# A change to a kernel

A Trainium2 kernel in raw Bass. Each change is traced through the code before it is run; then its result is given, and at the end why.

## The inputs

From the reference program:

~~~python
kernel_name = 'mk_audio_tower_d1_tok_audfeat512_r4_3da636'
_drawn_inputs = setup_inputs
def setup_inputs(seed: int=0):
    np.random.seed(seed)
    _w = jnp.asarray
    def _rec_inputs():
        import jax
        import jax.numpy as jnp
        _rk = jax.random.key(seed)
        x = -0.000392918 + 0.999932 * jax.random.normal(jax.random.fold_in(_rk, 1), (64, 125, 128), jnp.float32)
        return x
    x = _rec_inputs()
    def _L0_tok_setup():
        import jax, jax.numpy as jnp
        import numpy as np
        from jax import lax
        B, T, D = (32, 256, 128)
        UNITS, WINDOW = (128, 3)
        key = jax.random.key(seed)
        k1, k2 = jax.random.split(key)
        x = jax.random.normal(k1, (B, T, D), dtype=jnp.float32)
        kernel = jax.random.normal(k2, (WINDOW, D, UNITS * 3), dtype=jnp.float32) * 0.05
        return {'x': x, 'kernel': kernel}
    _L0_tok_all = _L0_tok_setup()
    _L0_tok_in = {k: v for k, v in _L0_tok_all.items() if k in ('kernel',)}
    del _L0_tok_all
    def _L0_attn_setup():
        import jax, jax.numpy as jnp
        import numpy as np
        BATCH, SEQ, CH, ORDER = (4, 2048, 128, 64)
        def _rtf_kernel(A, B, L):
            C = A.shape[0]
            a = jnp.concatenate([jnp.ones((C, 1), A.dtype), A], axis=-1)
            a_f = jnp.fft.rfft(a, n=L, axis=-1)
            b_f = jnp.fft.rfft(B, n=L, axis=-1)
            return jnp.fft.irfft(b_f / a_f, n=L, axis=-1)
        key = jax.random.key(seed)
        k1, k2, k3 = jax.random.split(key, 3)
        x = jax.random.normal(k1, (BATCH, SEQ, CH), dtype=jnp.float32)
        A = 0.01 * jax.random.normal(k2, (CH, ORDER), dtype=jnp.float32)
        B = 0.01 * jax.random.normal(k3, (CH, ORDER), dtype=jnp.float32)
        h0 = jnp.zeros((1,), dtype=jnp.float32)
        return {'x': x, 'A': A, 'B': B, 'h0': h0}
    _L0_attn_all = _L0_attn_setup()
    _L0_attn_in = {k: v for k, v in _L0_attn_all.items() if k in ('A', 'B', 'h0')}
    del _L0_attn_all
    def _L0_ffn_setup():
        import jax, jax.numpy as jnp
        import numpy as np
        TOP_K = 2
        key = jax.random.key(seed)
        k1, k2, k3, k4 = jax.random.split(key, 4)
        B, S, D, F, E = (4, 128, 128, 512, 16)
        hidden_states = jax.random.normal(k1, (B, S, D), dtype=jnp.float32)
        gate_weight = jax.random.normal(k2, (E, D), dtype=jnp.float32) * 0.02
        w1 = jax.random.normal(k3, (E, F, D), dtype=jnp.float32) * 0.02
        w2 = jax.random.normal(k4, (E, D, F), dtype=jnp.float32) * 0.02
        return {'hidden_states': hidden_states, 'gate_weight': gate_weight, 'w1': w1, 'w2': w2}
    _L0_ffn_all = _L0_ffn_setup()
    _L0_ffn_in = {k: v for k, v in _L0_ffn_all.items() if k in ('gate_weight', 'w1', 'w2')}
    del _L0_ffn_all
    return {'x': x, 'L0_tok_kernel': _L0_tok_in['kernel'], 'L0_attn_A': _L0_attn_in['A'], 'L0_attn_B': _L0_attn_in['B'], 'L0_attn_h0': _L0_attn_in['h0'], 'L0_ffn_gate_weight': _L0_ffn_in['gate_weight'], 'L0_ffn_w1': _L0_ffn_in['w1'], 'L0_ffn_w2': _L0_ffn_in['w2']}
def setup_inputs(seed=0):
    import zlib
    import numpy as np
    out = dict(_drawn_inputs(seed))
    spreads = {}
    factors = {'L0_attn_A': 5.213}
    for name, (base, spread) in spreads.items():
        noise = np.random.default_rng([zlib.crc32(name.encode()), seed]).standard_normal(out[name].shape)
        drawn = base * np.exp(spread * noise) if base else spread * noise
        out[name] = jnp.asarray(drawn.astype(out[name].dtype))
    for name, factor in factors.items():
        out[name] = (out[name] * factor).astype(out[name].dtype)
    return out
~~~

## The kernel

This version passes the check below. Parts that the changes do not touch are left out, as marked.

~~~python
from contextlib import ExitStack
import numpy as np
import concourse.bass as bass
from concourse import mybir
FP32 = mybir.dt.float32
FP32R = mybir.dt.float32r
BF16 = mybir.dt.bfloat16
I32 = mybir.dt.int32
ALU = mybir.AluOpType
ACT = mybir.ActivationFunctionType
AX = mybir.AxisListType
B, TIN, D = 64, 125, 128
WIN = 3
T = TIN - WIN + 1
ORDER = 64
NF = T // 2 + 1
E, FF = 16, 512
EPS = 1e-5
CB = 4
# ... lines 20 to 32 left out
HB = 8
NHB = B // HB
QB = 16
# ... lines 36 to 43 stand in the diff
UNROLL = 24
GG = 3
GSLOTS = 8
GBUF = GG * GSLOTS
QA = 2
REGS = 6
NA = -(-(2 * QA * QB * T - E * (SLOT - 1)) // SLOT) // REGS * REGS
NB = NT - NA
# ... lines 52 to 54 left out
OG = 4
ON_ACT = 16
PER_Q = ON_ACT // OG
# ... lines 58 to 103 left out
def build(nc, x, wconv, fa, fb, h0, gate, w1, w2, dft, idft, route, match, out, kpad, table):
# ... lines 105 to 109 left out
    def sem(name):
        return ctx.enter_context(nc.semaphore(name))
    with ctx:
# ... lines 113 to 117 left out
        H = sb("H", [128, B, D])
        XN = sb("XN", [128, B, D])
# ... lines 120 to 128 left out
        def carve(*dims, dt=FP32):
            n = int(np.prod(dims))
            words = n if dt != BF16 else (n + 1) // 2
            part = arena[:, used[0]:used[0] + words]
            used[0] += words
            assert used[0] <= ARENA, used[0]
            if dt != FP32:
                part = part.bitcast(dt)[:, 0:n]
            if len(dims) == 2:
                part = part.rearrange("p (a b) -> p a b", a=dims[0])
            if len(dims) == 3:
                part = part.rearrange("p (a b c) -> p a b c", a=dims[0], b=dims[1])
# ... lines 141 to 151 left out
        x2T = carve(2, 4, T)
# ... lines 153 to 155 left out
        mm2 = carve(3, B)
        ve2 = carve(B)
        rs2 = carve(B)
# ... lines 159 to 170 left out
        at = used[0]
# ... lines 172 to 195 left out
        at = E * FF
# ... lines 197 to 207 left out
        mx = gl0[:, 0:2 * B].rearrange("p (n b) -> p n b", n=2)
        wgt = gl1[:, 0:3 * B].rearrange("p (n b) -> p n b", n=3)
# ... lines 210 to 217 left out
        ident = sb("ident", [128, 128])
# ... lines 219 to 237 left out
        oneb = sb("oneb", [128, 128], BF16)
# ... lines 239 to 249 left out
        P = [pb(f"P{n}") for n in range(8)]
        PG, PX, PH, PR, PW = P[0:3], P[3], (P[4], P[5]), P[5:7], P[7]
        PK = (P[4], P[7], P[7], P[7])
        PT = P[4]
        PRT = P[5]
        XP = (P[0], P[1], P[2], P[3], P[6], P[7])
# ... lines 256 to 263 stand in the diff
                MATCH_AT[q, a], at_ring = at_ring, at_ring + 1
        for m in range(12, E):
            W1_AT[m], at_ring = at_ring, at_ring + 1
# ... lines 267 to 321 left out
        ve2_ready = sem("ve2_ready")
        rstd2 = sem("rstd2")
# ... lines 324 to 329 stand in the diff
        diff_ready = sem("diff_ready")
        wgt_ready = sem("wgt_ready")
        onehot = sem("onehot")
        bits_ready = sem("bits_ready")
        ring_read = sem("ring_read")
        ring_mm = sem("ring_mm")
# ... lines 336 to 342 left out
        eid_mm = sem("eid_mm")
        eid_ready = sem("eid_ready")
# ... lines 345 to 364 left out
        xr = x.rearrange("(n b) t d -> n t b d", b=CB)
        w1r = w1.rearrange("e (q p) d -> p e q d", p=128)
# ... lines 367 to 373 stand in the diff
        def row_of(n):
            return XN[:, n] if n < UNROLLED else rows[(n - UNROLLED) % GBUF]
# ... lines 376 to 378 left out
        def store(queue, n):
            queue.wait_ge(mixed, n + 1)
            for lo, hi in ((0, SPLIT), (SPLIT, T)):
                queue.dma_start(ov[lo:hi, 4 * n:4 * n + 4], H[lo:hi, 4 * n:4 * n + 4]).then_inc(out_done, 16)
        block = ctx.enter_context(nc.Block())
        @block.sync
        def _(sp):
            def load_x(c):
                for lo, hi in ((0, SPLIT), (SPLIT, TIN)):
                    sp.dma_start(xin[lo:hi, c % XBUF], xr[c, lo:hi]).then_inc(x_in[c % XBUF], 16)
            wr = wconv.rearrange("w d n -> d w n")
            def load_wk(g):
                sp.dma_start(wk[:, :, g * D:(g + 1) * D], wr[:, :, g * D:(g + 1) * D]).then_inc(wk_in[g], 16)
# ... lines 392 to 396 left out
            sp.dma_start(ab[:, 0], fa).then_inc(ab_in, 16)
            sp.dma_start(ab[:, 1], fb).then_inc(ab_in, 16)
            sp.dma_start(dft_sb[:], dft).then_inc(ab_in, 16)
            sp.dma_start(idft_sb[:], idft).then_inc(ab_in, 16)
            sp.dma_start(h0c[:], bass.AP(h0.tensor, 0, [[0, 128], [1, 1]])).then_inc(ab_in, 16)
            sp.dma_start(gate_in[:], gate).then_inc(ab_in, 16)
            for n in range(2, XBUF):
                load_x(n)
            sp.dma_start(route_sb[:], route).then_inc(const_in, 16)
            sp.dma_start(match_in[:], match).then_inc(const_in, 16)
            sp.wait_ge(pool_const, 1)
            sp.dma_start(table[0:TROW, :], zero[:, 0:D]).then_inc(zero_out, 16)
            sp.dma_start(bass.AP(table.tensor, (TROW + T) * D, [[TROW * D, B], [1, (TROW - T) * D]]),
                         zero[0:B, 0:(TROW - T) * D]).then_inc(zero_out, 16)
            def load_piece(q):
                if q >= 2:
                    sp.wait_ge(hank_ready, q - 1)
                sp.dma_start(stage[:, q % 2], hankel(q)).then_inc(stage_in[q % 2], 16)
            for c in range(2, NCH):
                if c + 2 < NCH:
                    sp.wait_ge(x_transposed, c + 3 - XBUF)
                    load_x(c + 2)
                if c == HLAG:
                    sp.wait_ge(kpad_out, 16)
# ... lines 421 to 425 left out
            sp.wait_ge(conv_mm, HRES * HP // CG)
            sp.dma_start(w1raw[:, E // 2:E], w1r[:, E // 2:E]).then_inc(w1_in[0], 16)
            sp.wait_ge(conv_mm, NCG)
            sp.dma_start(w1raw[:, 0:E // 2], w1r[:, 0:E // 2]).then_inc(w1_in[1], 16)
            tv = table[TROW:, :].rearrange("(b t) d -> t b d", t=TROW)[0:T]
            def write_table(g):
# ... lines 432 to 437 stand in the diff
            def clear(m, lo, hi):
                sp.wait_ge(ring_mm, W1_AT[m] + 1)
                sp.dma_start(esum[:, lo * FF:hi * FF],
                             bass.AP(table.tensor, 0, [[0, 128], [1, (hi - lo) * FF]])).then_inc(esum_zero, 16)
            for g in range(QA):
                write_table(g)
            sp.wait_ge(zero_out, 32)
# ... lines 445 to 453 stand in the diff
                store(sp, n)
            sp.wait_ge(out_done, 4 * NHB * 16)
        @block.gpsimd
        def _(pool):
            pool.memset(onef[:], 1.0)
            pool.memset(oneb[:], 1.0)
# ... lines 460 to 464 left out
            pool.affine_select(out=ident[:], in_=onef[:], compare_op=ALU.is_equal, fill=0.0, base=0,
# ... lines 466 to 490 left out
            nc.gpsimd.tensor_scalar(cmat[:], ident[:], 1.0 / D, None, ALU.subtract).then_inc(pool_const, 1)
            same8 = same_in.unsqueeze(1).to_broadcast([128, 8, E])
            pool.wait_ge(const_in, 32)
            nc.gpsimd.tensor_scalar(matchb[:], match_in[:], 1.0, None, ALU.mult).then_inc(match_ok, 1)
# ... lines 495 to 504 left out
            nc.gpsimd.tensor_scalar(rankb[:], rank_in, 1.0, None, ALU.mult).then_inc(pool_const, 1)
            def rstd_of(g):
                pool.wait_ge(ve2_ready, g + 1)
                qb = slice(g * QB, (g + 1) * QB)
                nc.gpsimd.tensor_tensor(rs2[0:T, qb], ve2[0:T, qb], mhalf[0:T], ALU.pow).then_inc(rstd2, 1)
# ... lines 510 to 533 left out
            pool.wait_ge(table_out[0], 2 * QA * 16)
            pool.wait_ge(zero_out, 32)
            for g, (first, count) in enumerate(GROUPS):
                if g >= EARLY_GROUPS:
                    pool.wait_ge(group_mm, g - (GSLOTS if g >= EARLY_GROUPS + GSLOTS else EARLY_GROUPS) + 1)
                for n in range(first, first + count):
                    if n == QA * QB:
                        pool.wait_ge(table_out[1], 2 * (NQ - QA) * 16)
# ... lines 542 to 549 left out
            for i, e in enumerate(in_parts):
# ... lines 551 to 553 left out
                nc.gpsimd.tensor_tensor(suml[:, i % 2], esum[:, e * FF:(e + 1) * FF], sumh[:, i % 2].bitcast(FP32),
                                        ALU.subtract).then_inc(sum_low, 1)
        @block.tensor
        def _(pe):
            def x_transposes(c, k, nth):
                pe.wait_ge(x_in[k], 32 * (nth + 1))
# ... lines 560 to 564 left out
            def gate_products(g, k, wpart, xpart, place):
                for w in range(WIN):
                    mm = nc.tensor.matmul(PG[g][:, 0:NV], wpart[:, w, g * D:(g + 1) * D], xpart[:, k, w:w + NV],
                                          start=(place == 0 and w == 0), stop=(place == 2 and w == WIN - 1))
                return mm
            def gates(c, k):
                pe.wait_ge(xl_ready, c + 1)
                for g in range(3):
# ... lines 573 to 575 left out
                    for place, (wpart, xpart) in enumerate(((wh, xh), (wh, xl), (wl, xh))):
                        mm = gate_products(g, k, wpart, xpart, place)
                    mm.then_inc(gate_mm, 1)
# ... lines 579 to 584 stand in the diff
                    pe.wait_ge(H_ready, c - 1)
                for q in range(CB):
                    mm = nc.tensor.transpose(PH[k][0:T, q * D:(q + 1) * D], hT[:, k, q * T:(q + 1) * T], ident[:])
                mm.then_inc(h_transposed, 1)
            def w1_transposes(m):
                e = (m + E // 2) % E
                pe.wait_ge(w1_in[m // (E // 2)], 16)
                pe.wait_ge(ring_read, W1_AT[m] - 1)
                for q in range(4):
# ... lines 594 to 610 stand in the diff
            def counts_behind(q, lo, hi):
                if lo == 0:
                    pe.wait_ge(count_ready, q)
# ... lines 614 to 616 left out
                for c in range(lo, hi):
                    nc.tensor.matmul(PK[q][0:T, :], spread(c, T), samef[:].unsqueeze(1).to_broadcast([128, 4, 128]),
                                     start=(c == 0), stop=False)
# ... lines 620 to 625 stand in the diff
                                          start=True, stop=True)
                mm.then_inc(count_mm, 1)
                nc.tensor.matmul(bank[0:T, :], trib[0:T, 0:T], mask[0:T, q].unsqueeze(1).to_broadcast([T, 2, QW]),
                                 start=(q == 0), stop=False)
                pe.wait_ge(count_ready, q + 1)
                for h in range(2):
                    nc.tensor.matmul(both[:, :, h * 128:(h + 1) * 128], spread(2 * q + h, T),
                                     befb[:].unsqueeze(1).to_broadcast([128, 2, 128]), start=False, stop=False)
                nc.tensor.matmul(both[:, :, 128:256], spread(2 * q, T),
                                 samef[:].unsqueeze(1).to_broadcast([128, 2, 128]), start=False, stop=False)
                nc.tensor.matmul(bank[0:T, :], identb[0:T, 0:T], OH[0:T, q].rearrange("p k b e -> p (k b e)"),
                                 start=False, stop=True).then_inc(rank_mm, 1)
                base = P[q][:, 4:6]
                nc.tensor.matmul(base, oneb[0:1, :], biasb[0:1, :], start=True, stop=False)
                for c in range(2 * q):
                    nc.tensor.matmul(base, samef[:], spread(c, 2), start=False, stop=False)
                nc.tensor.matmul(P[q][:, 5:6], samef[:], cntP[:, 2 * q:2 * q + 1], start=False, stop=False)
                nc.tensor.matmul(base, befb[:], cntP[:, 2 * q:2 * q + 2], start=False, stop=True).then_inc(base_mm, 1)
# ... lines 644 to 649 stand in the diff
                        pe.wait_ge(ring_read, MATCH_AT[q, n // OG] + 1)
                    b, k = n // 2, n % 2
                    mm = nc.tensor.matmul(P[q][:, QW + b * E:QW + (b + 1) * E], ohl[q % 2][0:T, n],
                                          OHc[0:T, q % 2, k * QW + b * E:k * QW + (b + 1) * E], start=(k == 0),
# ... lines 654 to 667 stand in the diff
                                     start=True, stop=True).then_inc(ring_mm, 1)
# ... lines 669 to 674 stand in the diff
                mm.then_inc(VT_mm, 1)
            pe.wait_ge(pool_const, 1)
# ... lines 677 to 746 left out
            def totals(nth, chunks):
                for c in range(chunks):
# ... lines 749 to 754 stand in the diff
                pe.wait_ge(ends_ready, nth)
# ... lines 756 to 761 stand in the diff
                        mm = nc.tensor.matmul(bank[:, 0:HBs.shape[-1]], part[:, c], HBs[:, k, c],
                                              start=(c == 0 and k == 0), stop=(c == chunks - 1 and k == 1))
                mm.then_inc(code_mm, 1)
            def g_transposes(g, landed, sources):
# ... lines 766 to 768 left out
                for j, src in enumerate(sources):
                    mm = nc.tensor.transpose(PT[:, j * SLOT:(j + 1) * SLOT], src, ident[:])
# ... lines 771 to 783 left out
            def load_experts(parity, block):
                pe.load(words[parity], eid[0:1, bass.ds(block, 1)])
            def expert(n, bank, stat, k, signal):
# ... lines 787 to 790 left out
                elif n == 4:
                    pe.wait_ge(ring_read, MATCH_AT[NQ - 1, PER_Q - 1] + 1)
# ... lines 793 to 798 left out
            def expert_of(n):
                if n % REGS == 0 and n + REGS < NT:
                    if n + 2 * REGS > NA:
                        pe.wait_ge(eid_ready, 2)
                    load_experts((n // REGS + 1) % 2, n // REGS + 1)
                g = next(i for i, (first, count) in enumerate(GROUPS) if first <= n < first + count)
                pe.wait_ge(GT_ready, g + 1)
# ... lines 806 to 828 stand in the diff
            pick_transposes(0)
            matches(1)
            picks(1)
            pick_transposes(1)
# ... lines 833 to 850 stand in the diff
            for c in range(NCHUNK):
                nc.tensor.matmul(count_at, spread(c, 128), samef[:, 0:E], start=(c == 0), stop=(c == NCHUNK - 1))
            totals(2, NCHUNK)
# ... lines 854 to 866 stand in the diff
                if n % GG == 0:
                    transposes_of(n // GG + 1)
                expert_of(n)
                if n in RT_AT:
                    pe.wait_ge(R_ready, 1)
                    h = RT_AT.index(n)
                    if h == 0:
                        pe.wait_ge(ring_read, MATCH_AT[NQ - 1, PER_Q - 1] + 1)
                    else:
                        pe.wait_ge(RT_low, h)
                    for k in range(4):
                        b = (4 * h + k) * HB
                        mm = nc.tensor.transpose(PRT[:, k * T:(k + 1) * T],
                                                 L[0:T, b:b + HB].rearrange("p b e -> p (b e)"), ident[0:T, 0:T])
                    mm.then_inc(RT_mm, 1)
            with pe.Fori(0, PASSES) as i:
                for j in range(GSLOTS):
# ... lines 884 to 891 left out
                    for k in range(GG):
                        at = j * GG + k
# ... lines 894 to 907 left out
            for e in range(E):
# ... lines 909 to 913 left out
                else:
# ... lines 915 to 917 left out
                    nc.tensor.matmul(P[e % 4][:, :], oner[:], suml[:, k], start=False, stop=True).then_inc(hsum_mm, 1)
# ... lines 919 to 938 left out
        def _(act):
# ... lines 940 to 948 left out
            def copy_xT(c, k, first):
# ... lines 950 to 952 left out
                nc.scalar.copy(xh[:, k], PX[:, 0:XW]).then_inc(xh_ready, 1)
# ... lines 954 to 958 left out
            def copy_w1T(m):
                e = (m + E // 2) % E
                act.wait_ge(ring_mm, W1_AT[m] + 1)
                if m == 0:
                    act.wait_ge(zero_out, 32)
                    act.wait_ge(match_ok, 1)
                nc.scalar.copy(w1T[:, e * FF:(e + 1) * FF], PR[W1_AT[m] % 2][:, :]).then_inc(ring_read, 1)
            def filters(q, k, nth):
                act.wait_ge(stage_in[k], 16 * (nth + 1))
# ... lines 968 to 971 left out
                nc.scalar.copy(dst, stage[:, k, :, ::-1]).then_inc(hank_ready, 1)
# ... lines 973 to 978 left out
            nc.scalar.copy(abT[:].rearrange("p a c -> p (a c)"), PW[0:ORDER, 0:256]).then_inc(filt_ev, 1)
# ... lines 980 to 1015 left out
            nc.scalar.copy(gateT[:, 0:E], PW[:, 0:E]).then_inc(gateT_ready, 1)
            def norm2(b):
                g = b // QB
                act.wait_ge(nmr_ready, g + 1)
                a = nc.scalar.activation(XN[0:T, b], H[0:T, b], ACT.Identity, bias=nmr[0:T, b:b + 1],
                                         scale=rs2[0:T, b:b + 1])
# ... lines 1022 to 1031 stand in the diff
                    act.wait_ge(const_in, 32)
                if q >= 2:
                    act.wait_ge(pick_mm, q - 1)
                nc.scalar.mul(OHc[0:T, q % 2], OH[0:T, q].rearrange("p k b e -> p (k b e)"),
                              code_t[0:T]).then_inc(OHc_ready, 1)
            def copy_V(q):
# ... lines 1038 to 1040 left out
                nc.scalar.copy(Vs[:], P[q][:, QW:2 * QW]).then_inc(V_ready, 1)
            def copy_bits(q):
                act.wait_ge(bits_mm, q + 1)
                if q >= 1:
                    act.wait_ge(ring_mm, MATCH_AT[q - 1, PER_Q - 1] + 1)
                nc.scalar.copy(bitsT[:], PK[q][:, 0:T]).then_inc(bitsT_ready, 1)
            def low_onehots(q):
                if q >= 2:
                    act.wait_ge(pick_mm, q - 1)
                for a in range(PER_Q):
                    act.wait_ge(ring_mm, MATCH_AT[q, a] + 1)
                    nc.scalar.activation(ohl[q % 2][0:T, a * OG:(a + 1) * OG].rearrange("p n s -> p (n s)"),
                                         PR[MATCH_AT[q, a] % 2][0:T, :], ACT.Relu,
                                         bias=below[0:T]).then_inc(ring_read, 1)
            for n in range(7):
                copy_x2T(n)
            for n in range(7, 12):
# ... lines 1058 to 1079 stand in the diff
            def copy_GT(g, bank):
                act.wait_ge(group_mm, g + 1)
                copy_PT(bank, GG)
# ... lines 1083 to 1088 left out
            def silus_past(g):
                copy_of(g + 1)
                for n in range(GROUPS[g - 1][0] + 1 if g else 0, GROUPS[g][0] + 1):
                    silu_of(n)
                    if n in RT_AT:
                        h = RT_AT.index(n)
# ... lines 1095 to 1119 stand in the diff
            nc.scalar.activation(wgt[0:T, 2], wgt[0:T, 0], ACT.Sigmoid, scale=-1.0).then_inc(wgt_ready, 1)
            for g in range(UNROLLED // GG):
                silus_past(g)
# ... lines 1123 to 1128 left out
            def last_copy(nth):
                act.wait_ge(last_transposed, nth)
                copy_PT((TRIPLES + nth) % 2, 1)
# ... lines 1132 to 1141 left out
            for i, e in enumerate(in_parts):
                if i >= 2:
                    act.wait_ge(hsum_mm, in_parts[i - 2] + 1)
                nc.scalar.copy(sumh[:, i % 2], esum[:, e * FF:(e + 1) * FF]).then_inc(sum_high, 1)
            act.wait_ge(y_transposed, 1)
            for b in range(HB):
                nc.scalar.mul(yh[:, b], P[4][:, 0:128], bmask[:, b:b + 1]).then_inc(yh_ready, 1)
# ... lines 1149 to 1151 left out
        def _(dve):
            v = nc.vector
            def moments(st, m, ve, done, count, ready):
# ... lines 1155 to 1160 left out
                v.tensor_scalar(m[:, 2], m[:, 2], 1.0 / D, EPS, ALU.mult, ALU.add).then_inc(done, 1)
                dve.wait_ge(done, count + 2)
                v.tensor_scalar(m[:, 0], m[:, 0], 0.5, None, ALU.mult).then_inc(done, 1)
                v.tensor_tensor(ve, m[:, 1], m[:, 2], ALU.add).then_inc(ready, 1)
            def cell_sums(c, k):
                v.scalar_tensor_tensor(out=cc[:, k], in0=fg[:, k], scalar=-1.0, in1=zg[:, k],
                                       op0=ALU.add, op1=ALU.mult).then_inc(cell_step, 1)
# ... lines 1168 to 1170 left out
                v.tensor_tensor_scan(cc[:, k], fg[:, k], cc[:, k], 0.0, ALU.mult, ALU.subtract).then_inc(cell_step, 1)
            def cell_out(c, k):
# ... lines 1173 to 1175 left out
                v.tensor_tensor(hT[:, k], cc[:, k], og[:, k], ALU.mult).then_inc(h_ready, 1)
# ... lines 1177 to 1180 left out
            def H_of(c, q):
                at = c * CB + q
# ... lines 1183 to 1194 left out
            def norm(c, k):
                dve.wait_ge(rstd1, c + 1)
                for q in range(CB):
                    at = c * CB + q
# ... lines 1199 to 1202 left out
            def low_part(c, k):
                dve.wait_ge(xh_ready, c + 1)
                v.tensor_tensor(xl[:, k], PX[:, 0:XW], xh[:, k].bitcast(FP32), ALU.subtract).then_inc(xl_ready, 1)
            for g in range(3):
# ... lines 1207 to 1212 left out
                v.tensor_tensor(wl[:, :, n], wk[:, :, n], wh[:, :, n].bitcast(FP32), ALU.subtract).then_inc(wsplit, 1)
# ... lines 1214 to 1288 left out
            def bn(b):
                a = v.bn_stats(st2[0:T, b], H[0:T, b])
                if b % QB == QB - 1:
                    a.then_inc(bn2, 1)
            def moments2(g):
                qb = slice(g * QB, (g + 1) * QB)
                st, m = st2[0:T, qb], mm2[0:T, :, qb]
                dve.wait_ge(bn2, 3 * g + 1)
                v.tensor_tensor(m[:, 1], st[:, :, 1], st[:, :, 4], ALU.subtract)
                v.tensor_tensor(m[:, 2], st[:, :, 2], st[:, :, 5], ALU.add)
                v.tensor_tensor(m[:, 0], st[:, :, 1], st[:, :, 4], ALU.add).then_inc(bn2, 1)
                dve.wait_ge(bn2, 3 * g + 2)
                v.scalar_tensor_tensor(out=m[:, 1], in0=m[:, 1], scalar=0.25, in1=m[:, 1], op0=ALU.mult, op1=ALU.mult)
                v.tensor_scalar(m[:, 0], m[:, 0], 0.5, None, ALU.mult)
                v.tensor_scalar(m[:, 2], m[:, 2], 1.0 / D, EPS, ALU.mult, ALU.add).then_inc(bn2, 1)
                dve.wait_ge(bn2, 3 * g + 3)
                v.tensor_tensor(ve2[0:T, qb], m[:, 1], m[:, 2], ALU.add).then_inc(ve2_ready, 1)
            def shift(g):
                dve.wait_ge(rstd2, g + 1)
                qb = slice(g * QB, (g + 1) * QB)
                v.scalar_tensor_tensor(out=nmr[0:T, qb], in0=mm2[0:T, 0, qb], scalar=-1.0, in1=rs2[0:T, qb],
                                       op0=ALU.mult, op1=ALU.mult).then_inc(nmr_ready, 1)
# ... lines 1311 to 1315 left out
            def top2(q, between):
                def then(ins, i):
                    rs[0] += 1
                    ins.then_inc(route_step, 1)
                    between(i)
                    dve.wait_ge(route_step, rs[0])
                def each(part):
                    return part.unsqueeze(2).to_broadcast([T, QB, E])
                rk = rankb[0:T].unsqueeze(1).to_broadcast([T, QB, E])
                qb = slice(q * QB, (q + 1) * QB)
                given = P[q][0:T, 0:QW].rearrange("p (b e) -> p b e", b=QB)
                rest = LW[0:T, q % 2]
                dve.wait_ge(logits_mm, 4 * q + 4)
                for k, src in enumerate((given, rest)):
                    pick, best, first = OH[0:T, q, k], mx[0:T, k, qb], firstb[0:T, k]
                    then(v.tensor_reduce(best, src, AX.X, ALU.max), 6 * k)
                    then(v.tensor_tensor(pick, src, each(best), ALU.is_equal), 6 * k + 1)
                    then(v.tensor_tensor(pick, pick, rk, ALU.mult), 6 * k + 2)
                    then(v.tensor_reduce(first, pick, AX.X, ALU.max), 6 * k + 3)
                    a = v.tensor_tensor(pick, rk, each(first), ALU.is_equal)
                    then(a, 6 * k + 4)
                    if k == 0:
                        then(v.scalar_tensor_tensor(out=rest, in0=pick, scalar=NEG, in1=given, op0=ALU.mult,
                                                    op1=ALU.add), 5)
                both = mask[0:T, q].rearrange("p (b e) -> p b e", b=QB)
                v.tensor_tensor(both, OH[0:T, q, 0], OH[0:T, q, 1], ALU.add).then_inc(mask_ready, 1)
            def counts(q):
                dve.wait_ge(count_mm, q + 1)
                v.tensor_copy(cntP[:, 2 * q:2 * q + 2], P[q][:, 0:2]).then_inc(count_ready, 1)
# ... lines 1345 to 1374 left out
            def placed(q):
                dve.wait_ge(VT_mm, q + 1)
                for h in range(2):
                    c = 2 * q + h
                    src = P[q][:, h * 128:(h + 1) * 128]
                    v.scalar_tensor_tensor(out=VTa[:, c], in0=iotb[:, 0:128], scalar=Rlo[:, c:c + 1], in1=src,
                                           op0=ALU.is_ge, op1=ALU.mult)
                    v.scalar_tensor_tensor(out=VTb[:, c], in0=iotb[:, 0:128], scalar=Rlo[:, c:c + 1], in1=src,
                                           op0=ALU.is_lt, op1=ALU.mult).then_inc(VT_ready, 1)
            def nothing(i):
                pass
            dve.wait_ge(pool_const, 4)
            for b in range(2 * QB):
                bn(b)
                if b == QB - 1:
                    moments2(0)
            moments2(1)
            def more_stats(g):
                def between(i):
                    lo = g * QB + (4 * i + 2) // 3
# ... lines 1395 to 1403 stand in the diff
                step(v.tensor_scalar(tiles_i[:, 1:2], tiles_i[:, 0:1], 7, None, ALU.arith_shift_right))
                if nth == 1:
                    v.tensor_copy(tiles_f[:, 0:1], tiles_i[:, 1:2])
                    v.tensor_copy(tilesb[:, 0:1], tiles_i[:, 1:2]).then_inc(tiles_ready, 1)
                else:
                    step(v.tensor_copy(tiles_f[:, 1:2], tiles_i[:, 1:2]))
                    v.tensor_tensor(tilesb[:, 1:2], tiles_f[:, 1:2], taken[:], ALU.subtract).then_inc(tiles_ready, 1)
            def tile_ends(n):
                v.scalar_tensor_tensor(out=ends[:, 0:n], in0=iotb[0:E - 1, 0:n], scalar=tend[0:E - 1, 0:1],
                                       in1=pow16[0:E - 1, 0:n], op0=ALU.is_ge, op1=ALU.mult).then_inc(ends_ready, 1)
# ... lines 1414 to 1431 left out
            def tile_onehots(HBs, c):
                n = HBs.shape[-1]
                for k in range(2):
                    v.tensor_scalar(HBs[:, k, c], iotb[:, 0:n], RX[:, k, c:c + 1], code_b[:, c:c + 1],
                                    ALU.is_equal, ALU.mult).then_inc(HB_ready, 1)
            def experts_of_tiles(nth, lo, n):
                dve.wait_ge(eid_mm, nth)
                word = slice(lo // REGS, (lo + n) // REGS)
                step(v.tensor_reduce(eidf[0:1, word], eid_at[nth - 1].rearrange("p (n k) -> p n k", k=REGS), AX.X, ALU.add))
                v.tensor_copy(eid[0:1, word], eidf[0:1, word]).then_inc(eid_ready, 1)
            def index_list(nth, bank, lo, n):
                dve.wait_ge(code_mm, nth)
                at = idx[:, lo:lo + n]
                step(v.tensor_scalar(at, bank[:, 0:n].bitcast(I32), 16, None, ALU.arith_shift_right))
                v.tensor_scalar(at, at, float((127 - EXPO - 1) * TROW), own_row, ALU.subtract, ALU.max).then_inc(idx_ready, 1)
            words = [dve.alloc_register(f"dve_experts{k}") for k in range(2)]
            place = dve.alloc_register("dve_place")
            def load_experts(parity, block):
                dve.load(words[parity], eid[0:1, bass.ds(block, 1)])
            def accumulate(n, bank, k):
# ... lines 1452 to 1457 left out
                at = esum[:, bass.ds(first, FF)]
                v.tensor_tensor(at, at, bank[:, :], ALU.add).then_inc(esum_step, 1)
            def add_tile(n):
                if n == 0:
                    dve.wait_ge(esum_zero, 64)
                if n % REGS == 0 and n + REGS < NT:
                    if n + 2 * REGS > NA:
                        dve.wait_ge(eid_ready, 2)
# ... lines 1466 to 1478 left out
            places_in_list(2 * QA, ALU.is_ge)
            low_onehots(1, 0)
            low_onehots(1, 1)
            for c in range(2 * QA):
                tile_onehots(HBA, c)
            placed(0)
            placed(1)
            index_list(1, P[4], 0, NA)
            tile_ends(NA)
            top2(2, more_stats(2))
            for b in range(2 * QB + (4 * 11 + 2) // 3, 3 * QB):
                bn(b)
# ... lines 1491 to 1498 stand in the diff
                if i in (7, 9):
# ... lines 1500 to 1530 stand in the diff
            for n in range(16):
                add_tile(n)
            dve.wait_ge(wgt_ready, 1)
            dve.wait_ge(pick_mm, NQ)
            by_quarter = [a[0:T].rearrange("p (q b) e -> p q b e", q=NQ) for a in (L, Ltmp)]
            for k, dst in enumerate(by_quarter):
                w = wgt[0:T, 1 + k].rearrange("p (q b) -> p q b", q=NQ).unsqueeze(3).to_broadcast([T, NQ, QB, E])
                step(v.tensor_tensor(dst, OH[0:T, :, k], w, ALU.mult))
                add_tile(16 + k)
            v.tensor_tensor(L[0:T], L[0:T], Ltmp[0:T], ALU.add).then_inc(R_ready, 1)
            for n in range(18, UNROLLED):
                add_tile(n)
                if n in RT_AT:
                    h = RT_AT.index(n)
                    dve.wait_ge(RT_high, h + 1)
                    v.tensor_tensor(xl[:, h, 0:4 * T], PRT[:, 0:4 * T], xh[:, h, 0:4 * T].bitcast(FP32),
                                    ALU.subtract).then_inc(RT_low, 1)
# ... lines 1548 to 1555 left out
            for e in range(E):
# ... lines 1557 to 1559 left out
                v.tensor_tensor_reduce(out=junk[e % 2], in0=w2_sb[:, e], in1=P[e % 4][:, :], scale=1.0, scalar=0.0,
                                       op0=ALU.mult, op1=ALU.add, accum_out=y[:, e:e + 1]).then_inc(y_step, 1)
            dve.wait_ge(y_step, E)
            v.tensor_tensor(yrep[:], y.unsqueeze(1).to_broadcast([128, HB, E]),
                            small[:, 1].unsqueeze(1).to_broadcast([128, HB, E]), ALU.mult).then_inc(y_step, 1)
# ... lines 1565 to 1571 left out
            for n in range(2 * NHB):
                dve.wait_ge(mix_mm, n + 1)
                hv = H[0:T, 4 * n:4 * (n + 1)].rearrange("p b c -> p (b c)")
                v.tensor_tensor(hv, P[n % 4][0:T, :], hv, ALU.add).then_inc(mixed, 1)
# ... lines 1576 to 1594 left out
~~~

## The check

Each version is built for the chip and then run in the instruction-level simulator with its race detector on. The run must end, and the outputs must be finite and agree with the reference within bounds. A version can fail by a data race, a semaphore race, a deadlock, NaN or inf, wrong values, a read of memory that it has not written, or a refusal by the build. The simulator fills memory that was never written with NaN and refuses most reads of bytes that still belong to an earlier tile. The race detector takes semaphore waits and drains, with what follows from them, as order. Queue order serves between TensorE's matmuls and transposes, except in the row-tile case below; on another engine it does not order a compute instruction's write after an earlier compute instruction's read, whatever the distance. It also counts as data races, when nothing orders them, two engines on one PSUM bank and 32-partition quadrant, reads included; two matmuls from different row tiles of one tiling mode into one bank and quadrant; and two Pool instructions in which different Q7 cores both read or both write the same 16 partitions, the cores being counted from each operand's start partition. A wait on an engine's compute instruction covers its earlier compute instructions. Most reads of SBUF or PSUM bytes last written under another tensor's name are refused, padding included.

## Change 1, to the kernel above

~~~diff
--- before.py
+++ after.py
@@ -36,8 +36,10 @@
 NQ = B // QB
 QW = QB * E
 NORM_POOL = (8, 8, 0, 0)
-NORM_ACT = [list(range(q * QB, (q + 1) * QB - NORM_POOL[q])) for q in range(NQ)]
+NORM_DVE = (0, 0, 0, 6)
+NORM_ACT = [list(range(q * QB, (q + 1) * QB - NORM_POOL[q] - NORM_DVE[q])) for q in range(NQ)]
 NCHUNK = 2 * NQ
+X2_FIRST = 13
 SLOT = 128
 NTOK = B * T
 NT = (2 * NTOK + E * (SLOT - 1)) // SLOT
@@ -256,8 +258,12 @@
         total_at, base_at, count_at = P[2][:, 400:401], P[2][:, 402:403], P[2][:, 384:384 + E]
         eid_at = (P[0][0:1, 408:408 + NA], P[2][0:1, 408:408 + NB])
         W1_AT, MATCH_AT = {}, {}
-        at_ring = 2 * NHB
-        for part, q in ((range(0, 2), 0), ((), 1), (range(2, 10), 2), (range(10, 12), 3)):
+        X2_AT = list(range(X2_FIRST))
+        at_ring = X2_FIRST
+        for part, q in (((), 0), ((), 1), (range(0, 10), 2), (range(10, 12), 3)):
+            if q == 2:
+                X2_AT += range(at_ring, at_ring + 2 * NHB - X2_FIRST)
+                at_ring += 2 * NHB - X2_FIRST
             for m in part:
                 W1_AT[m], at_ring = at_ring, at_ring + 1
             for a in range(PER_Q):
@@ -324,6 +330,7 @@
         nmr_ready = sem("nmr_ready")
         xn2_act = sem("xn2_act")
         xn2_pool = sem("xn2_pool")
+        xn2_dve = sem("xn2_dve")
         logits_mm = sem("logits_mm")
         route_step = sem("route_step")
         mask_ready = sem("mask_ready")
@@ -367,7 +374,7 @@
         FILT_LAST = 12
         W1_FIRST = 12
         RT_AT = (23, 26)
-        RSTD_AT = (8, 18)
+        RSTD_AT = (7, 19)
         in_parts = list(range(3, E, 2))
         def expert_bank(n):
             return XP[n % len(XP)]
@@ -432,6 +439,8 @@
                 sp.wait_ge(xn2_act, g + 1)
                 if NORM_POOL[g]:
                     sp.wait_ge(xn2_pool, g + 1)
+                if NORM_DVE[g]:
+                    sp.wait_ge(xn2_dve, 1)
                 for lo, hi in ((0, SPLIT), (SPLIT, T)):
                     sp.dma_start(tv[lo:hi, g * QB:(g + 1) * QB],
                                  XN[lo:hi, g * QB:(g + 1) * QB]).then_inc(table_out[g // QA], 16)
@@ -445,9 +454,9 @@
             clear(7, 8, 16)
             write_table(2)
             clear(11, 0, 4)
-            write_table(3)
             clear(13, 4, 6)
             clear(15, 6, 8)
+            write_table(3)
             sp.wait_ge(group_mm, EARLY_GROUPS)
             sp.dma_start(w2_sb, w2.rearrange("e d f -> d e f")).then_inc(w2_in, 16)
             for n in range(0, 2 * NHB, 2):
@@ -579,6 +588,11 @@
             def keep_warm(bank, n):
                 for _ in range(n):
                     nc.tensor.matmul(bank[:, 0:128], onef[:], onef[:], start=True, stop=True)
+            def stay_warm(n, wide=False):
+                place = P[1][:, :] if wide else P[3][:, 256:512]
+                cols = oneb[:].unsqueeze(1).to_broadcast([128, 4 if wide else 2, 128])
+                for _ in range(n):
+                    nc.tensor.matmul(place, oneb[:], cols, start=True, stop=True)
             def h_transposes(c, k, first):
                 pe.wait_ge(h_ready, c + 1)
                 if not first:
@@ -594,17 +608,18 @@
                     mm = nc.tensor.transpose(PR[W1_AT[m] % 2][:, q * 128:(q + 1) * 128], w1raw[:, e, q], ident[:])
                 mm.then_inc(ring_mm, 1)
             def logits(n):
-                pe.wait_ge(ring_read, n + 1)
+                pe.wait_ge(ring_read, X2_AT[n] + 1)
                 bank, at = P[n // 4], (n % 4) * 64
                 for q in range(4):
                     mm = nc.tensor.matmul(bank[0:T, at + q * E:at + q * E + WARM], x2T[:, n % 2, q], gateT[:, 0:WARM],
                                           start=True, stop=True)
                 mm.then_inc(logits_mm, 1)
             def x2_transposes(n):
-                if n >= 2:
-                    pe.wait_ge(ring_read, n - 1)
+                at = X2_AT[n]
+                if at >= 2:
+                    pe.wait_ge(ring_read, at - 1)
                 for q in range(4):
-                    mm = nc.tensor.transpose(PR[n % 2][:, q * T:(q + 1) * T], H[0:T, 4 * n + q], ident[0:T, 0:T])
+                    mm = nc.tensor.transpose(PR[at % 2][:, q * T:(q + 1) * T], H[0:T, 4 * n + q], ident[0:T, 0:T])
                 mm.then_inc(ring_mm, 1)
             def spread(c, n):
                 return cntP[:, c:c + 1].to_broadcast([128, n])
@@ -620,6 +635,7 @@
             def ranks(q):
                 bank = PK[q]
                 both = bank[0:T, :].rearrange("p (k n) -> p k n", k=2)
+                stay_warm((0, 4, 2, 1)[q], q >= 2)
                 pe.wait_ge(mask_ready, q + 1)
                 for h in range(2):
                     mm = nc.tensor.matmul(P[q][:, h:h + 1], mask[0:T, q, h * 128:(h + 1) * 128], oneb[0:T, 0:1],
@@ -644,6 +660,8 @@
             def picks(q):
                 pe.wait_ge(OHc_ready, q + 1)
                 for n in range(2 * QB):
+                    if n == ON_ACT - OG:
+                        stay_warm(3 if q < 2 else 1, q >= 2)
                     if n >= ON_ACT:
                         pe.wait_ge(onehot, q * ((2 * QB - ON_ACT) // OB) + (n - ON_ACT) // OB + 1)
                     else:
@@ -654,14 +672,20 @@
                                           stop=(k == 1))
                 mm.then_inc(pick_mm, 1)
             def bit_transposes(q):
+                stay_warm((5, 6, 8, 4)[q], q >= 2)
                 pe.wait_ge(bits_ready, q + 1)
                 if q >= 1:
                     pe.wait_ge(bitsT_ready, q)
                 nc.tensor.transpose(PK[q][:, 0:T], bits_f[0:T], ident[0:T, 0:T]).then_inc(bits_mm, 1)
             def matches(q):
+                stay_warm((4, 3, 1, 5)[q], q >= 2)
                 pe.wait_ge(bitsT_ready, q + 1)
                 for a in range(PER_Q):
                     at = MATCH_AT[q, a]
+                    if a == 2 and q == 0:
+                        tile_base(1)
+                    if a == 2 and q != 2:
+                        stay_warm(3 if q == 3 else 5, q == 3)
                     pe.wait_ge(ring_read, at - 1)
                     part = slice(a * OG * BITS, (a + 1) * OG * BITS)
                     nc.tensor.matmul(PR[at % 2][0:T, :], bitsT[part, :], matchb[part, :],
@@ -669,6 +693,7 @@
                     if q == 2 and a >= 1:
                         counts_behind(3, 2 * (a - 1), 2 * a)
             def pick_transposes(q):
+                stay_warm(2 if q >= 2 else 4, q >= 2)
                 pe.wait_ge(V_ready, q + 1)
                 for h in range(2):
                     mm = nc.tensor.transpose(P[q][:, h * 128:(h + 1) * 128], Vs[:, h * 128:(h + 1) * 128], ident[:])
@@ -749,6 +774,8 @@
                     mm = nc.tensor.matmul(total_at, samef[:], cntP[:, c:c + 1], start=(c == 0), stop=(c == chunks - 1))
                 mm.then_inc(total_mm, 1)
             def tile_base(nth):
+                if nth == 2:
+                    stay_warm(4, True)
                 pe.wait_ge(tiles_ready, nth)
                 nc.tensor.matmul(base_at, befe[:], tilesb[:, nth - 1:nth], start=True, stop=True).then_inc(tile_base_mm, 1)
             def tile_experts(nth, n):
@@ -756,6 +783,8 @@
                 nc.tensor.matmul(eid_at[nth - 1], onef[0:E - 1, 0:1], ends[:, 0:n], start=True, stop=True).then_inc(eid_mm, 1)
             def codes(nth, bank, HBs, chunks, before):
                 for c in range(chunks):
+                    if c >= chunks - 2:
+                        stay_warm((2 if c == chunks - 2 else 1) * (2 if nth == 1 else 1), nth == 2)
                     pe.wait_ge(VT_ready, c + 1)
                     for k, part in enumerate((VTa, VTb)):
                         pe.wait_ge(HB_ready, before + 2 * c + k + 1)
@@ -806,23 +835,19 @@
                 j = n - GROUPS[g][0]
                 signal = last_mm if n >= NT - REGS else group_mm if j == 0 else None
                 expert(n, expert_bank(n), GTs[:, g % 2, j * SLOT:(j + 1) * SLOT], n, signal)
-            for n in range(2 * NHB):
+            for n in range(X2_FIRST):
                 x2_transposes(n)
                 if n == 10:
                     ranks(0)
-                if n == 13:
+                if n == 12:
                     counts_behind(1, 0, 2)
-                if n == 14:
-                    ranks(1)
-                    totals(1, 2 * QA)
                 if n >= 1:
                     logits(n - 1)
-            logits(2 * NHB - 1)
+            ranks(1)
+            totals(1, 2 * QA)
+            logits(X2_FIRST - 1)
             pe.wait_ge(match_ok, 1)
-            for m in range(0, 2):
-                w1_transposes(m)
             bit_transposes(0)
-            tile_base(1)
             matches(0)
             picks(0)
             bit_transposes(1)
@@ -833,18 +858,23 @@
             codes(1, P[4], HBA, 2 * QA, 0)
             counts_behind(2, 0, 4)
             tile_experts(1, NA)
-            for m in range(2, 8):
+            for n in range(X2_FIRST, 2 * NHB):
+                x2_transposes(n)
+                if n > X2_FIRST:
+                    logits(n - 1)
+            logits(2 * NHB - 1)
+            for m in range(0, 5):
                 w1_transposes(m)
             ranks(2)
-            for m in range(8, 10):
+            for m in range(5, 10):
                 w1_transposes(m)
             bit_transposes(2)
             matches(2)
             picks(2)
+            ranks(3)
             pick_transposes(2)
             for m in range(10, 12):
                 w1_transposes(m)
-            ranks(3)
             bit_transposes(3)
             matches(3)
             pe.wait_ge(VT_ready, 6)
@@ -854,13 +884,13 @@
             tile_base(2)
             picks(3)
             pick_transposes(3)
+            tile_experts(2, NB)
             for m in range(12, E):
                 w1_transposes(m)
             pe.wait_ge(idx_ready, 1)
             transposes_of(0)
             pe.wait_ge(eid_ready, 1)
             load_experts(0, 0)
-            tile_experts(2, NB)
             codes(2, P[7], HBB, NCHUNK, 4 * QA)
             pe.wait_ge(ring_read, W1_AT[E - 1] + 1)
             for n in range(UNROLLED):
@@ -1022,10 +1052,10 @@
                 if b == NORM_ACT[g][-1]:
                     a.then_inc(xn2_act, 1)
             def copy_x2T(n):
-                act.wait_ge(ring_mm, n + 1)
+                act.wait_ge(ring_mm, X2_AT[n] + 1)
                 if n >= 2:
                     act.wait_ge(logits_mm, n - 1)
-                nc.scalar.copy(x2T[:, n % 2].rearrange("p b t -> p (b t)"), PR[n % 2][:, 0:4 * T]).then_inc(ring_read, 1)
+                nc.scalar.copy(x2T[:, n % 2].rearrange("p b t -> p (b t)"), PR[X2_AT[n] % 2][:, 0:4 * T]).then_inc(ring_read, 1)
             def code_OH(q):
                 act.wait_ge(mask_ready, q + 1)
                 if q == 0:
@@ -1058,22 +1088,22 @@
                 for b in NORM_ACT[0][2 * (n - 7):2 * (n - 6)]:
                     norm2(b)
                 copy_x2T(n)
-            for n in range(12, 16):
-                if n == 14:
-                    code_OH(0)
-                for b in NORM_ACT[1][2 * (n - 12):2 * (n - 11)]:
-                    norm2(b)
-                copy_x2T(n)
+            copy_x2T(12)
+            code_OH(0)
+            for b in NORM_ACT[1][:4]:
+                norm2(b)
             code_OH(1)
-            for m in range(0, 2):
-                copy_w1T(m)
             copy_bits(0)
             low_onehots(0)
             copy_V(0)
+            for b in NORM_ACT[1][4:]:
+                norm2(b)
             copy_bits(1)
             low_onehots(1)
             copy_V(1)
-            for m in range(2, 8):
+            for n in range(X2_FIRST, 2 * NHB):
+                copy_x2T(n)
+            for m in range(0, 5):
                 copy_w1T(m)
             def copy_PT(bank, count):
                 nc.scalar.copy(GTs[:, bank, 0:count * SLOT], PT[:, 0:count * SLOT]).then_inc(GT_ready, 1)
@@ -1095,25 +1125,27 @@
                         act.wait_ge(RT_mm, h + 1)
                         nc.scalar.copy(xh[:, h, 0:4 * T], PRT[:, 0:4 * T]).then_inc(RT_high, 1)
             code_OH(2)
-            for m in range(8, 10):
+            for m in range(5, 10):
                 copy_w1T(m)
             copy_bits(2)
             low_onehots(2)
+            for b in NORM_ACT[2][:2]:
+                norm2(b)
             copy_V(2)
+            code_OH(3)
             for m in range(10, 12):
                 copy_w1T(m)
-            for b in NORM_ACT[2]:
-                norm2(b)
-            code_OH(3)
             copy_bits(3)
             low_onehots(3)
-            for b in NORM_ACT[3][:6]:
+            for b in NORM_ACT[2][2:8]:
                 norm2(b)
             copy_V(3)
-            for b in NORM_ACT[3][6:]:
+            for b in NORM_ACT[2][8:]:
                 norm2(b)
             for m in range(12, E):
                 copy_w1T(m)
+            for b in NORM_ACT[3]:
+                norm2(b)
             copy_of(0)
             act.wait_ge(diff_ready, 2)
             nc.scalar.activation(wgt[0:T, 1], wgt[0:T, 0], ACT.Sigmoid)
@@ -1395,9 +1427,10 @@
                     for b in range(lo, min(g * QB + (4 * i + 6) // 3, (g + 1) * QB)):
                         bn(b)
                 return between
-            top2(0, nothing)
-            shift(0)
-            shift(1)
+            def shifts(i):
+                if i in (2, 8):
+                    shift(i // 8)
+            top2(0, shifts)
             def tile_counts(nth):
                 dve.wait_ge(total_mm, nth)
                 step(v.tensor_scalar(tiles_i[:, 0:1], total_at, float((nth - 1) * (SLOT - 1)), None, ALU.add))
@@ -1491,8 +1524,6 @@
             counts(2)
             moments2(2)
             experts_of_tiles(1, 0, NA)
-            dve.wait_ge(eid_ready, 1)
-            load_experts(0, 0)
             def between(i):
                 if i == 5:
                     places(2)
@@ -1500,31 +1531,36 @@
                     low_onehots(2, (i - 7) // 2)
                 if i == 10:
                     shift(2)
-                if i not in (5, 7, 9):
-                    for b in range(3 * QB + 2 * i, min(3 * QB + 2 * i + 2, 4 * QB)):
-                        bn(b)
             top2(3, between)
             counts(3)
-            for b in [58, 59, 62, 63]:
+            v.tensor_tensor(wgt[0:T, 0], mx[0:T, 0], mx[0:T, 1], ALU.subtract).then_inc(diff_ready, 1)
+            for b in range(3 * QB, 3 * QB + 6):
                 bn(b)
-            moments2(3)
-            v.tensor_tensor(wgt[0:T, 0], mx[0:T, 0], mx[0:T, 1], ALU.subtract).then_inc(diff_ready, 1)
             places(3)
             placed(2)
             low_onehots(3, 0)
+            for b in range(3 * QB + 6, 4 * QB):
+                bn(b)
+            moments2(3)
             dve.wait_ge(total_mm, 2)
             step(v.tensor_scalar(small[:, 0], count_at, 1.0, None, ALU.max))
             tile_counts(2)
             low_onehots(3, 1)
-            shift(3)
             second_list()
             places_in_list(NCHUNK, ALU.is_lt)
             dve.wait_ge(code_mm, 1)
             for c in range(NCHUNK):
                 tile_onehots(HBB, c)
+            shift(3)
             experts_of_tiles(2, NA, NB)
             placed(3)
+            for b in range(4 * QB - NORM_DVE[3], 4 * QB):
+                a = v.tensor_scalar(XN[0:T, b], H[0:T, b], mm2[0:T, 0, b:b + 1], rs2[0:T, b:b + 1],
+                                    ALU.subtract, ALU.mult)
+            a.then_inc(xn2_dve, 1)
             index_list(2, P[7], NA, NB)
+            dve.wait_ge(eid_ready, 1)
+            load_experts(0, 0)
             dve.wait_ge(diff_ready, 1)
             v.tensor_tensor(wgt[0:T, 0], wgt[0:T, 0], rs2[0:T], ALU.mult).then_inc(diff_ready, 1)
             step(v.reciprocal(small[:, 1], small[:, 0]))
~~~

### Trace

1. Hunks in order.
- Constants: `NORM_DVE`, a shorter `NORM_ACT`, `X2_FIRST = 13`.
- Ring numbering: `X2_AT`, `W1_AT`, `MATCH_AT` on `PR` = P[5], P[6].
- New semaphore `xn2_dve`; `RSTD_AT` becomes (7, 19).
- Sync queue: extra wait in `write_table`, and `write_table(3)` goes after two clears.
- TensorE: `stay_warm` into P[3][:, 256:512] or P[1]; new waits in `logits` and `x2_transposes`; `tile_base(1)` inside `matches(0)`; the last three transposes late; `ranks(3)` earlier; `tile_experts(2, NB)` earlier.
- ScalarE: copies, norms and `code_OH` reordered.
- VectorE: shifts inside `top2(0)`; bn, diff, `shift(3)` and `load_experts` moved; six norms into XN.

2. Ring numbers. x2 0..12 take 0..12. Matches(0) take 13..16 and matches(1) 17..20. x2 13..15 take 21..23. w1 0..9 take 24..33, matches(2) 34..37, w1 10,11 38,39, matches(3) 40..43, w1 12..15 44..47. TensorE issues exactly that order: loop to 12, matches 0 and 1, x2 13..15, w1 0..4, 5..9, matches(2), w1 10,11, matches(3), w1 12..15. ScalarE copies in the same order. Each writer waits `ring_read` at-1: entry 13 waits 12, so entry 11 of the same bank is read; entry 23 waits 22; entry 47 waits 46. All agree.

3. x2T slots. `copy_x2T(12)` waits `logits_mm` 11, given by logits(10), issued at n=11. `copy_x2T(13)` waits 12 and `copy_x2T(15)` waits 14, from logits(13), issued after x2_transposes(14). x2_transposes(15) needs `ring_read` 22, which copy 13 supplies. No cycle. Does a buffer written in the longer x2T life (ohl, Vs, bitsT) share its arena bytes? The overlay lines are left out; the printed carve puts x2T before `mm2`, `ve2`, `rs2`, which stay live late. Nothing printed shows an alias.

4. TensorE against VectorE at the early split. `ranks(1)` waits `mask_ready` 2, needing logits_mm 8; those precede it. `logits(12)` comes after and nothing in top2(1) needs it. `top2(2)` needs 12 and `top2(3)` needs 16; logits(13..15) come after `tile_experts(1, NA)` and need only ScalarE copies after `copy_V(1)`. `tile_base(1)` at a == 2 waits `tiles_ready` 1, whose producer needs `totals(1, 2 * QA)`, already issued. Base code issued it before any match, so VectorE does not need matches first.

5. Narrow `stay_warm`, q < 2, codes(1). Who reads P[3]? The convolution's PX readers are behind `ranks(0)`'s mask wait, as VectorE and ScalarE reached that phase. logits(12) writes columns from 0 and is not read until top2(3), after the last narrow call. The start flag clears the bank's bits, not data, as the Trainium skill's PSUM page says, and no sum is open in P[3]. In `picks` the call falls at n = 12, between a k=1 and a k=0, and in another bank.

6. Wide `stay_warm`, P[1] whole. The first is in ranks(2). Its earlier readers include top2(1), counts(1), places(1), copy_V(1) and placed(1). `codes(1, ...)` waits `VT_ready` 4, so placed(1) is finished and the rest before it. After that only TensorE uses P[1] until expert 1. Codes(2) accumulates in P[7], ranks(3) in P[7], so no group is broken. The operands are oneb bf16, 512 or 256 columns, one bank.

7. Moved `ranks(3)`. It waits `mask_ready` 4, at the end of top2(3), whose inner places(2) and low_onehots(2) need ranks(2) and older picks, and shift(2) needs rstd2 3. Picks(2) gets its onehots from inside top2(3). P[7] was read by copy_bits(2) before matches(2). counts(3) reads P[3] and TensorE waits `count_ready` 4 before the base columns. ScalarE's two norms before `copy_V(2)` wait nmr_ready 3, set at i == 10; `code_OH(3)` follows. Closed.

8. Moved `tile_experts(2, NB)`. It waits `ends_ready` 2, from `second_list()`, which follows tile_base(2). The w1 transposes it now precedes are not needed by that VectorE work. It writes P[2][408..]: placed(2) is behind `VT_ready` 6, and total, count and base reads precede the ends. Expert 2 reuses P[2] after codes(2), which waits VT_ready 8, and placed(3) follows `experts_of_tiles(2, ...)`. Closed.

9. Shifts in top2(0). i == 2 gives shift(0) and i == 8 gives shift(1), both visited. `rstd2` needs only ve2_ready 1 and 2, produced before. Could Pool hold rstd_of(1) behind mask_ready 1? Its call lines are left out.

10. New VectorE norms, b = 58..63. `mm2[0:T, 0]` is the halved sum, ordered by the bn2 wait in moments2(3); `rs2` comes from Pool, ordered by shift(3)'s `rstd2` 4. (H - mean) * rs equals the scale-and-bias form. ScalarE has 48..57, ten blocks, last 57 incrementing xn2_act to 4. `write_table(3)` waits xn2_act 4 and xn2_dve 1. The operands are fp32 SBUF.

11. rstd for g=3. RSTD_AT 18 to 19 and 8 to 7 stay within the same triples of gathers, if groups are triples as GG says, so no new group wait is met before shift(3). The use lines are left out. shift(3) delays placed(3), not anything the gather at 19 needs.

12. Statistics and diff. bn runs 48..53, then 54..63, block 63 last with the increment, then moments2(3) waits bn2 10. The diff reads mx after top2's route_step waits. `wgt` is in gl1, whose earlier owner is long finished.

13. Sync queue. clear(13) and clear(15) wait ring_mm 46 and 48, and neither depends on table 3: Pool needs `table_out[1]` only at n = 32. esum_zero still totals 64. The later `load_experts(0, 0)` waits eid_ready 1; both increments are VectorE's, in order, and word 0 is from the first.

14. The orderings close. The riskiest new access is the full-bank warm write to P[1], closed by codes(1)'s `VT_ready` wait; the remaining doubt is the unprinted arena overlay and Pool calls. A pass is forecast.

Verdict before the run: it passes the check (chance of passing: 80 in 100).

### Result

The version passed the check. It also gave the right result on a Trainium2 chip.

## Why change 1 passed

A near version failed with a data race:

~~~text
PsumBankConflict: PSUM bank conflict (core 0): PE WRITE(P2) and the earlier DVE READ(P2) both use PSUM bank 2, partitions 0-31, and nothing orders them: the earlier instruction is DVE instruction #621 and engine PE is only synchronized with DVE instructions through #620.
Prior Instruction I-6034 : DVE TensorReduce wait:S[eid_mm]>=2 out=[dt.float32@arena_set+8906:[[10128, 1], [1, 16]]] in=[dt.float32@P2_set+408:[[512, 1], [6, 16], [1, 6]]] op=AluOpType.add axis=AxisListType.X  update:S[route_step]++1
[cut]
~~~

From that version to this one:

~~~diff
--- before.py
+++ after.py
@@ -885,4 +885,5 @@
             picks(3)
             pick_transposes(3)
+            tile_experts(2, NB)
             for m in range(12, E):
                 w1_transposes(m)
@@ -891,5 +892,4 @@
             pe.wait_ge(eid_ready, 1)
             load_experts(0, 0)
-            tile_experts(2, NB)
             codes(2, P[7], HBB, NCHUNK, 4 * QA)
             pe.wait_ge(ring_read, W1_AT[E - 1] + 1)
@@ -1553,6 +1553,6 @@
                 tile_onehots(HBB, c)
             shift(3)
+            experts_of_tiles(2, NA, NB)
             placed(3)
-            experts_of_tiles(2, NA, NB)
             for b in range(4 * QB - NORM_DVE[3], 4 * QB):
                 a = v.tensor_scalar(XN[0:T, b], H[0:T, b], mm2[0:T, 0, b:b + 1], rs2[0:T, b:b + 1],
~~~

The fragile place is bank P[2]. `experts_of_tiles(2, NA, NB)` reduces the expert numbers out of `eid_at[1]`, which is `P[2][0:1, 408:408 + NB]`, and a later TensorE write reuses that bank. In order, `XP` makes it likely expert 2.

VectorE issues `experts_of_tiles(2, NA, NB)` before `placed(3)`. The second increment of `placed(3)` raises `VT_ready` to 8. `codes(2, P[7], HBB, NCHUNK, 4 * QA)` waits `VT_ready` c + 1, so 8 at its last chunk, before any expert. By the checker's rule that a wait on an engine's compute instruction covers its earlier compute instructions, the reduce is ordered before the reuse.

In the near version `placed(3)` came first. The message names the reduce, DVE #621, with `wait:S[eid_mm]>=2` and input `P2_set+408`, and says PE is synchronized only through #620, likely the last instruction of `placed(3)`. `eid_ready` 1 covers only the first list. The swap in the third hunk closes this. The earlier kernel has the same protected order. In both versions `tile_experts(2, NB)` precedes `codes(2, ...)`; had it followed in this one, `placed(3)` would wait on `eid_mm` 2 while `codes` waits on `VT_ready` (not run). Its move upward only issues it earlier.

The Trainium skill's PSUM page makes two engines on one bank and quadrant a real collision, reads included.

The trace in hindsight. Step 8 decided it: "codes(2), which waits VT_ready 8, and placed(3) follows `experts_of_tiles(2, ...)`" is the pair that closes P[2]; the near version had the wait but not the second half. Step 14 ranked the P[1] warm write as riskiest, while the near run broke at P[2]. Recounted: ring entries 13..47, `logits_mm` 11 and 14, `bn2` 10, blocks 58..63, `esum_zero` 64. Steps 3, 9, 11 and 12 leaned on unprinted arena, Pool, group and `gl1` lines, and step 8 on the unseen body of `second_list()`. The simulator pass settles those doubts for the checker; the chip run adds a right result there.

To carry over. When a PSUM read or a semaphore-raising step moves on one engine, check that the last read of a bank still precedes the increment that the bank's next writer waits for.
